# A change to a kernel

A Trainium2 kernel in Tile. Each change is traced through the code before it is run; then its result is given, and at the end why.

## The inputs

The reference program's inputs, by name, type and shape:

~~~text
x: float32 [64, 64, 128]
ctx_1024: float32 [64, 64, 128]
mask_BxSx1_ff1: float32 [64, 64, 1]
mask_BxSx1024_bf0: bool [64, 64, 128]
mask_Bx1xSxS2_if1: int32 [64, 1, 64, 64]
mask_Bx1xSxS2_ik0: int32 [64, 1, 64, 64]
L0_xattn_content_bias: float32 [16, 64]
L0_xattn_position_bias: float32 [16, 64]
L0_xattn_Wq: float32 [128, 1024]
L0_xattn_Wk: float32 [128, 1024]
L0_xattn_Wv: float32 [128, 1024]
L0_xattn_Wr: float32 [128, 1024]
L0_xattn_Wo: float32 [1024, 128]
L0_xattn_ln1_g: float32 [128]
L0_xattn_ln1_b: float32 [128]
L0_xattn_W1: float32 [128, 512]
L0_xattn_b1: float32 [512]
L0_xattn_W2: float32 [512, 128]
L0_xattn_b2: float32 [128]
L0_xattn_ln2_g: float32 [128]
L0_xattn_ln2_b: float32 [128]
L1_xattn_msa_Wv: float32 [8, 8]
L1_xattn_msa_Wk: float32 [8, 8]
L1_xattn_msa_Wq: float32 [8, 8]
L1_xattn_msa_Wo: float32 [128, 128]
L1_xattn_msa_bo: float32 [128]
L1_xattn_ca_Wv: float32 [8, 8]
L1_xattn_ca_Wk: float32 [8, 8]
L1_xattn_ca_Wq: float32 [8, 8]
L1_xattn_ca_Wo: float32 [128, 128]
L1_xattn_ca_bo: float32 [128]
L1_xattn_ff_W1: float32 [512, 128]
L1_xattn_ff_b1: float32 [512]
L1_xattn_ff_W2: float32 [128, 512]
L1_xattn_ff_b2: float32 [128]
L1_xattn_ln1_g: float32 [128]
L1_xattn_ln1_b: float32 [128]
L1_xattn_ln2_g: float32 [128]
L1_xattn_ln2_b: float32 [128]
L1_xattn_ln3_g: float32 [128]
L1_xattn_ln3_b: float32 [128]
L2_xattn_Wt: float32 [128, 128]
L2_xattn_bt: float32 [128]
L2_xattn_Wv: float32 [128, 128]
L2_xattn_bv: float32 [128]
L2_xattn_Wg: float32 [128, 256]
L2_xattn_bg: float32 [128]
L2_xattn_gamma: float32 [128]
L2_xattn_beta: float32 [128]
L3_xattn_sa_ln_g: float32 [128]
L3_xattn_sa_ln_b: float32 [128]
L3_xattn_sa_in_w: float32 [384, 128]
L3_xattn_sa_in_b: float32 [384]
L3_xattn_sa_out_w: float32 [128, 128]
L3_xattn_sa_out_b: float32 [128]
L3_xattn_ca_q_ln_g: float32 [128]
L3_xattn_ca_q_ln_b: float32 [128]
L3_xattn_ca_kv_ln_g: float32 [128]
L3_xattn_ca_kv_ln_b: float32 [128]
L3_xattn_ca_in_w: float32 [384, 128]
L3_xattn_ca_in_b: float32 [384]
L3_xattn_ca_out_w: float32 [128, 128]
L3_xattn_ca_out_b: float32 [128]
L3_xattn_moe_ln_g: float32 [128]
L3_xattn_moe_ln_b: float32 [128]
L3_xattn_router_w: float32 [8, 128]
L3_xattn_router_b: float32 [8]
L3_xattn_e_fc1_w: float32 [8, 512, 128]
L3_xattn_e_fc1_b: float32 [8, 512]
L3_xattn_e_fc2_w: float32 [8, 128, 512]
L3_xattn_e_fc2_b: float32 [8, 128]
~~~

## The kernel

This version passes the check below. Parts that the changes do not touch are left out, as marked.

~~~python
from contextlib import ExitStack
import concourse.bass as bass
import concourse.tile as tile
from concourse import mybir
from concourse.masks import make_identity
from concourse._compat import with_exitstack
F32 = mybir.dt.float32
I32 = mybir.dt.int32
U8 = mybir.dt.uint8
AF = mybir.ActivationFunctionType
ALU = mybir.AluOpType
AX = mybir.AxisListType
P = 128
B = 64
S = 64
D = 128
NB = 8
T = NB * S
NBLK = T // P
NG = B // NB
SB = 4
NP = 8
NE = 8
NFC = 4
NEG = -1.0e30
EPS = 1e-5
_C = {}
_n = 0
for _name, _w in [
    ("cb", 8), ("pb", 8), ("l0_b1", 4), ("npm", 32), ("l1_b1", 4), ("bt", 1), ("bv", 1),
    ("sa_g", 1), ("sa_b", 1), ("cq_g", 1), ("cq_b", 1), ("ckv_g", 1), ("ckv_b", 1),
    ("moe_g", 1), ("moe_b", 1), ("sa_in_b", 3), ("ca_in_b", 3), ("fc1_b", 32),
]:
    _C[_name] = (_n, _n + _w)
    _n += _w
NCOL = _n
_ROWS = [
# ... lines 38 to 42 left out
_R = {name: i * P for i, name in enumerate(_ROWS)}
_RB = len(_ROWS) * P
NROW = _RB + NE
@with_exitstack
def kernel_body(ctx: ExitStack, tc: tile.TileContext, a: dict, out: bass.AP):
    nc = tc.nc
    const = ctx.enter_context(tc.tile_pool(name="const", bufs=1))
    work = ctx.enter_context(tc.tile_pool(name="work", bufs=2))
    dram = ctx.enter_context(tc.tile_pool(name="dram", bufs=3, space=bass.MemoryType.DRAM))
    psc = ctx.enter_context(tc.tile_pool(name="psc", bufs=1, space=bass.MemoryType.PSUM))
    psm = ctx.enter_context(tc.tile_pool(name="psm", bufs=3, space=bass.MemoryType.PSUM))
    psa = ctx.enter_context(tc.tile_pool(name="psa", bufs=1, space=bass.MemoryType.PSUM))
    def ctile(shape, name, dtype=F32):
        return const.tile(shape, dtype, tag=name, name=name)
    def wtile(shape, tag, bufs, dtype=F32):
        return work.tile(shape, dtype, tag=tag, bufs=bufs, name=tag)
    def pmm(name="mm"):
        return psm.tile([P, 512], F32, tag="mm", name=name)
    def psco(k):
        return psc.tile([P, 512], F32, tag=f"sc{k}", name=f"sc{k}")
    def v3(ap, n):
        return ap.rearrange("p (a b) -> p a b", a=n)
    def last(ap, n):
        return ap.unsqueeze(2).to_broadcast([ap.shape[0], ap.shape[1], n])
    def mid(ap, n):
        return ap.unsqueeze(1).to_broadcast([ap.shape[0], n, ap.shape[1]])
    kvs = {}
    def load_group(g):
        kv = wtile([P, NB, 2, S], "kv", 2)
        for j, name in ((1, "xT"), (0, "ctxT")):
            nc.sync.dma_start(
                kv[:, :, j, :],
                a[name][:, g * T : (g + 1) * T].rearrange("d (b i) -> d b i", i=S),
            )
        m8 = wtile([P, NBLK, P], "m8", 2, U8)
        nc.sync.dma_start(
            m8,
            a["mask0"][g * NB : (g + 1) * NB].rearrange("(k b) q j -> (b q) k j", b=2),
        )
        kvs[g] = (kv, m8)
    cols = ctile([P, NCOL], "cols")
    nc.sync.dma_start(cols, a["cols"])
    def col(name, i=0):
        at = _C[name][0] + i
        return cols[:, at : at + 1]
    wq0 = ctile([P, 1024], "wq0")
    wk0 = ctile([P, 1024], "wk0")
    wv0 = ctile([P, 1024], "wv0")
    nc.sync.dma_start(wq0, a["wq0"])
    load_group(0)
    nc.scalar.dma_start(wk0, a["wk0"])
    nc.scalar.dma_start(wv0, a["wv0"])
    wo0 = ctile([P, NP, D], "wo0")
    w1_0 = ctile([P, 512], "w1_0")
    w2_0 = ctile([P, NFC, D], "w2_0")
    rows = ctile([P, NROW], "rows")
    bd_small = ctile([P, 6, 8], "bd_small")
    bd = ctile([P, 6, P], "bd")
    wo1 = ctile([P, 2, D], "wo1")
    ff1 = ctile([P, 512], "ff1")
    ff2 = ctile([P, NFC, D], "ff2")
    w2l = ctile([P, 4, D], "w2l")
    in3 = ctile([P, 2, 3 * D], "in3")
    wo3 = ctile([P, 2, D], "wo3")
    rw = ctile([P, NE], "rw")
    fc2b = ctile([NE, D], "fc2b")
    rT = ctile([P, NP, P], "rT")
    wr0 = [wtile([P, 512], "h1", 6) for _ in range(2)]
    peT = wtile([P, P], "z", 2)
    nc.scalar.dma_start(peT, a["peT"])
    for h in range(2):
        nc.scalar.dma_start(wr0[h], a["wr0"][:, h * 512 : (h + 1) * 512])
    nc.scalar.dma_start(wo0, a["wo0"].rearrange("(p c) d -> c p d", c=P))
    nc.scalar.dma_start(w1_0, a["w1_0"])
    nc.scalar.dma_start(w2_0, a["w2_0"].rearrange("(f c) d -> c f d", c=P))
    nc.scalar.dma_start(rows, a["rows"].to_broadcast([P, NROW]))
    nc.scalar.dma_start(bd_small, a["bd"])
    nc.scalar.dma_start(wo1, a["wo1"])
    nc.scalar.dma_start(ff1, a["ff1"])
    nc.scalar.dma_start(ff2, a["ff2"].rearrange("(f c) d -> c f d", c=P))
    nc.scalar.dma_start(w2l, a["w2l"])
    nc.scalar.dma_start(in3, a["in3"])
    nc.scalar.dma_start(wo3, a["wo3"])
    nc.scalar.dma_start(rw, a["rw"])
    nc.scalar.dma_start(fc2b, a["fc2b"])
    for h in range(2):
        pr = pmm("pr")
        for k in range(4):
            ks = slice(k * P, (k + 1) * P)
            nc.tensor.matmul(pr[:, ks], lhsT=wr0[h][:, ks], rhs=peT, start=True, stop=True)
        nc.vector.tensor_copy(rT[:, 4 * h : 4 * h + 4, :], v3(pr[:, :], 4))
    def row(name, n=P):
        at = _R[name] if name != "rb" else _RB
        return rows[:, at : at + n]
    ident = ctile([P, P], "ident")
    make_identity(nc, ident[:, :])
    hm = ctile([P, 16], "hm")
    nc.vector.tensor_reduce(
        hm, ident.rearrange("p (h e) -> p h e", e=8), axis=AX.X, op=ALU.add
    )
    m4 = ctile([P, 4], "m4")
    nc.vector.tensor_reduce(
        m4, hm.rearrange("p (g j) -> p j g", j=4), axis=AX.X, op=ALU.add
    )
    for i in range(6):
        nc.vector.tensor_tensor(
            bd[:, i, :].rearrange("p (h e) -> p h e", e=8),
            mid(bd_small[:, i, :], 16),
            last(hm[:, :], 8),
            ALU.mult,
        )
    nhalf = ctile([P, NBLK], "nhalf")
    nc.gpsimd.memset(nhalf, -0.5)
    desc = ctile([P, NE], "desc")
    for e in range(NE):
        nc.gpsimd.memset(desc[:, e : e + 1], float(NE - e))
    bqm = ctile([P, 2, 4], "bqm")
    for i, name in enumerate(("sa_in_b", "ca_in_b")):
        nc.vector.tensor_scalar(bqm[:, i, :], m4, col(name), None, ALU.mult)
    vb = ctile([P, NB, 8, 18], "vb")
    nc.gpsimd.memset(vb, 0.0)
    nc.gpsimd.memset(vb[0:64, :, :, 8:9], 1.0)
    nc.gpsimd.memset(vb[64:128, :, :, 17:18], 1.0)
    def transpose4(src):
        pt = pmm("tr4")
        for k in range(NBLK):
            nc.tensor.transpose(pt[:, k * P : (k + 1) * P], src[:, k * P : (k + 1) * P], ident)
        return pt
    def turned(src, tag="T", bufs=3, engine="scalar"):
        pt = transpose4(src)
        t = wtile([P, T], tag, bufs)
        if engine == "scalar":
            nc.scalar.copy(t, pt)
        else:
            nc.vector.tensor_copy(t, pt)
        return t
    def normalise(dst, src, npm=None):
        st = wtile([P, NBLK, 6], "st6", 2)
        mv = wtile([P, NBLK, 2], "mv", 2)
        rs = wtile([P, NBLK], "rs", 2)
        for k in range(NBLK):
            nc.vector.bn_stats(st[:, k, :], src[:, k * P : (k + 1) * P])
        for k in range(NBLK):
            nc.vector.bn_aggr(mv[:, k, :], st[:, k, :])
        nc.vector.tensor_scalar(
            rs, mv[:, :, 1:2].rearrange("p a b -> p (a b)"), EPS, None, ALU.add
        )
        nc.gpsimd.tensor_tensor(rs, rs, nhalf, ALU.pow)
        if npm is not None:
            nc.gpsimd.tensor_tensor(rs, rs, npm, ALU.mult)
        for k in range(NBLK):
            nc.vector.tensor_scalar(
                dst[:, k * P : (k + 1) * P],
                src[:, k * P : (k + 1) * P],
                mv[:, k, 0:1],
                rs[:, k : k + 1],
                ALU.subtract,
                ALU.mult,
            )
    def affine(dst, src, g, b, npm=None):
        nc.gpsimd.tensor_tensor(v3(dst[:, :], NBLK), v3(src[:, :], NBLK), mid(row(g), NBLK), ALU.mult)
        if npm is None:
            nc.gpsimd.tensor_tensor(v3(dst[:, :], NBLK), v3(dst[:, :], NBLK), mid(row(b), NBLK), ALU.add)
        else:
            for k in range(NBLK):
                nc.vector.scalar_tensor_tensor(
                    dst[:, k * P : (k + 1) * P], row(b), npm[:, k : k + 1],
                    dst[:, k * P : (k + 1) * P], op0=ALU.mult, op1=ALU.add,
                )
    def add_row(t, name):
        nc.gpsimd.tensor_tensor(v3(t[:, :], NBLK), v3(t[:, :], NBLK), mid(row(name), NBLK), ALU.add)
    def project(srcT, w):
        ps = pmm("proj")
        nc.tensor.matmul(ps if srcT.ndim == 2 else v3(ps[:, :], NB), lhsT=w, rhs=srcT, start=True, stop=True)
        return ps
    def tokens_by(srcT, w, n=1):
        ps = pmm("tok")
        for k in range(NBLK):
            for c in range(n):
                nc.tensor.matmul(
                    ps[:, k * P : (k + 1) * P],
                    lhsT=srcT(c)[:, k * P : (k + 1) * P],
                    rhs=w(c),
                    start=(c == 0),
                    stop=(c == n - 1),
                )
        return ps
    def feed_forward(srcT, w1, b1, w2):
        hs = []
        for c in range(NFC):
            ps = project(srcT, w1[:, c * P : (c + 1) * P])
            h = wtile([P, T], "h1", 6)
            if c % 2:
                nc.scalar.activation(h, ps, AF.Relu, bias=col(b1, c))
            else:
                nc.vector.tensor_scalar(h, ps, col(b1, c), 0.0, ALU.add, ALU.max)
            hs.append(h)
        return tokens_by(lambda c: hs[c], lambda c: w2[:, c, :], NFC)
    def small_heads(qT, kvT, wq, wk, wv, wo, scale, bias=None, maskb=None):
        psq = project(qT, wq)
        qv = wtile([P, NB, 2, 2, S], "qv", 1)
# ... lines 244 to 259 left out
        kT = wtile([P, T], "kT1", 2)
# ... lines 261 to 286 left out
        for hb in range(2):
# ... lines 288 to 325 left out
                pT = wtile([P, 512], "pT", 5)
# ... lines 327 to 332 left out
            for i in range(4):
                b = 4 * hb + i
                qp = slice(64 * (b % 2), 64 * (b % 2) + 64)
                for g in range(4):
                    for s2 in range(2):
                        at = (i // 2) * 144 + (2 * g + s2) * 18
                        nc.tensor.matmul(
                            av[qp, at : at + 18],
                            lhsT=pTs[g][:, i * P + s2 * S : i * P + (s2 + 1) * S],
                            rhs=vb[:, b, 2 * g + s2, :],
                            start=True,
                            stop=True,
                        )
            av4 = av[:, 0:288].rearrange("p (k c) -> p k c", c=9)
            rec = wtile([P, 32], "rec", 2)
            nc.vector.reciprocal(rec, av4[:, :, 8:9].rearrange("p k c -> p (k c)"))
            nc.vector.tensor_tensor(
                o[:, hb * 256 : (hb + 1) * 256].rearrange("p (k c) -> p k c", c=8),
                av4[:, :, 0:8],
                last(rec[:, :], 8),
                ALU.mult,
            )
        oT = turned(o)
        return tokens_by(lambda c: oT, lambda c: wo)
    def l0_front(g, p, kv, maskb):
        cs = slice(p * P, (p + 1) * P)
        psq = project(kv[:, :, 1, :], wq0[:, cs])
        qc = wtile([P, T], "qc", 2)
        qp = wtile([P, T], "qp", 2)
        nc.scalar.activation(qp, psq, AF.Identity, bias=col("pb", p))
        nc.vector.tensor_scalar(qc, psq, col("cb", p), None, ALU.add)
        pbd = [psco(2), psco(3)]
        for k in range(NBLK):
            for r in range(2):
                rp = slice(64 * r, 64 * r + 64)
                nc.tensor.matmul(
                    pbd[r][:, k * P : (k + 1) * P],
                    lhsT=qp[rp, k * P : (k + 1) * P],
                    rhs=rT[rp, p, :],
                    start=True,
                    stop=True,
                )
        st = wtile([P, 8, P + 1], "stage", 1)
        nc.gpsimd.memset(st[:, :, 0:1], 0.0)
        nc.vector.tensor_copy(st[:, 0:4, 1 : P + 1], v3(pbd[0][:, :], 4))
        nc.scalar.copy(st[:, 4:8, 1 : P + 1], v3(pbd[1][:, :], 4))
        scr = dram.tile([8, P * (P + 1)], F32, tag="scr", name="scr")
        nc.sync.dma_start(scr.rearrange("k (p c) -> p k c", c=P + 1), st)
        sk = wtile([P, 8, P], "skew", 2)
        for b2 in range(2):
            at = b2 * S * (P + 1) + S
            nc.sync.dma_start(
                sk[64 * b2 : 64 * b2 + 64, :, :],
                scr[:, at : at + S * P].rearrange("k (i j) -> i k j", j=P),
            )
        kT = wtile([P, NB, P], "kT0", 2)
        v = wtile([P, NB, P], "v0", 2)
        for hb in range(2):
            hs = slice(4 * hb, 4 * hb + 4)
            psk = pmm("psk")
            nc.tensor.matmul(
                psk, lhsT=wk0[:, cs], rhs=kv[:, hs, :, :].rearrange("p b c i -> p (b c i)"),
                start=True, stop=True,
            )
            if hb:
                nc.vector.tensor_copy(kT[:, hs, :], v3(psk[:, :], 4))
            else:
                nc.scalar.copy(kT[:, hs, :], v3(psk[:, :], 4))
            psv = pmm("psv0")
            for i in range(4):
                nc.tensor.matmul(
                    psv[:, i * P : (i + 1) * P],
                    lhsT=kv[:, 4 * hb + i, :, :].rearrange("p c i -> p (c i)"),
                    rhs=wv0[:, cs],
                    start=True,
                    stop=True,
                )
            if hb:
                nc.scalar.copy(v[:, hs, :], v3(psv[:, :], 4))
            else:
                nc.vector.tensor_copy(v[:, hs, :], v3(psv[:, :], 4))
        for r in range(2):
            nc.gpsimd.tensor_tensor(sk[:, 4 * r : 4 * r + 4, :], sk[:, 4 * r : 4 * r + 4, :], maskb, ALU.add)
        return qc, kT, v, sk
    def l0_back(p, qc, kT, v, sk, acc):
        psc2 = [psco(0), psco(1)]
        for b in range(NB):
            for r in range(2):
                rp = slice(64 * r, 64 * r + 64)
                bp = slice(64 * (b % 2), 64 * (b % 2) + 64)
                nc.tensor.matmul(
                    psc2[r][bp, (b // 2) * P : (b // 2 + 1) * P],
                    lhsT=qc[rp, b * S : (b + 1) * S],
                    rhs=kT[rp, b, :],
                    start=True,
                    stop=True,
                )
        av = pmm("av0")
        for r in range(2):
            s = wtile([P, NBLK, P], "s", 5)
            nm = wtile([P, NBLK], "nm", 4)
            sm = wtile([P, NBLK], "sm", 4)
            nc.vector.tensor_tensor(s, v3(psc2[r][:, :], 4), sk[:, 4 * r : 4 * r + 4, :], ALU.add)
            nc.vector.tensor_reduce(nm, s, axis=AX.X, op=ALU.max, negate=True)
            nc.vector.tensor_scalar(nm, nm, 0.125, None, ALU.mult)
            for k in range(NBLK):
                nc.scalar.activation(
                    s[:, k, :], s[:, k, :], AF.Exp, scale=0.125,
                    bias=nm[:, k : k + 1], accum_out=sm[:, k : k + 1],
                )
            nc.vector.reciprocal(sm, sm)
            nc.gpsimd.tensor_tensor(s, s, last(sm[:, :], P), ALU.mult)
            pt = pmm("pt0")
            for k in range(NBLK):
                nc.tensor.transpose(pt[:, k * P : (k + 1) * P], s[:, k, :], ident)
            pT = wtile([P, T], "pT", 5)
            if r:
                nc.vector.tensor_copy(pT, pt)
            else:
                nc.scalar.copy(pT, pt)
            rp = slice(64 * r, 64 * r + 64)
            for b in range(NB):
                nc.tensor.matmul(
                    av[rp, b * S : (b + 1) * S],
                    lhsT=v[:, b, rp],
                    rhs=pT[:, b * S : (b + 1) * S],
                    start=True,
                    stop=True,
                )
        cx = wtile([P, T], "cx", 2)
        nc.vector.tensor_copy(cx, av)
        nc.tensor.matmul(acc, lhsT=wo0[:, p, :], rhs=cx, start=(p == 0), stop=(p == NP - 1))
    def layer0(g, kv, m8):
        maskb = wtile([P, NBLK, P], "mb0", 1)
        nc.vector.tensor_scalar(maskb, m8, NEG, None, ALU.mult)
        npm = cols[:, _C["npm"][0] + NBLK * g : _C["npm"][0] + NBLK * (g + 1)]
        acc = psa.tile([P, T], F32, tag="acc", name="acc")
        front = l0_front(g, 0, kv, maskb)
        for p in range(NP):
            ahead = l0_front(g, p + 1, kv, maskb) if p + 1 < NP else None
            l0_back(p, *front, acc)
            front = ahead
        zT = wtile([P, T], "T", 3)
        nc.vector.tensor_tensor(
            v3(zT[:, :], NB), v3(acc[:, :], NB), kv[:, :, 1, :], ALU.add
        )
        pz = transpose4(zT)
        o1 = wtile([P, T], "res", 3)
        normalise(o1, pz, npm)
        affine(o1, o1, "l0_g1", "l0_be1", npm)
        o1T = turned(o1)
        pf = feed_forward(o1T, w1_0, "l0_b1", w2_0)
        add_row(o1, "l0_b2")
        z = wtile([P, T], "z", 2)
        nc.vector.tensor_tensor(z, pf, o1, ALU.add)
        normalise(z, z, npm)
        x1 = wtile([P, T], "res", 3)
        affine(x1, z, "l0_g2", "l0_be2", npm)
        return x1
    def residual_ln(ps, x, bo, g, b):
        add_row(x, bo)
        z = wtile([P, T], "z", 2)
        nc.vector.tensor_tensor(z, ps, x, ALU.add)
        normalise(z, z)
        y = wtile([P, T], "res", 3)
        affine(y, z, g, b)
        return y
    def load_mask(g, name):
        mi = wtile([P, NB, S], "mi", 1, I32)
        for s2 in range(2):
            nc.sync.dma_start(
                mi[64 * s2 : 64 * s2 + 64, :, :],
                a[name][g * NB : (g + 1) * NB].rearrange("b o q k -> q (b o) k"),
            )
        mb = wtile([P, NB, S], "mb", 2)
        nc.vector.tensor_scalar(mb, mi, 0.0, NEG, ALU.is_equal, ALU.mult)
        return mb
    def layer1(g, x1, kv):
        mself = load_mask(g, "mask_tgt")
        mcross = load_mask(g, "mask_src")
        sc = 1.0 / float(D) ** 0.5
        xT = turned(x1)
        ps = small_heads(
            xT[:, :], v3(xT[:, :], NB), bd[:, 2, :], bd[:, 1, :], bd[:, 0, :], wo1[:, 0, :], sc, maskb=mself
        )
        y = residual_ln(ps, x1, "msa_bo", "l1_g1", "l1_be1")
        yT = turned(y)
        ps = small_heads(
            yT[:, :], kv[:, :, 0, :], bd[:, 5, :], bd[:, 4, :], bd[:, 3, :], wo1[:, 1, :], sc, maskb=mcross
        )
        y2 = residual_ln(ps, y, "ca_bo", "l1_g2", "l1_be2")
        y2T = turned(y2)
        ps = feed_forward(y2T, ff1, "l1_b1", ff2)
        return residual_ln(ps, y2, "ff_b2", "l1_g3", "l1_be3")
    def layer2(x2, kv):
        wt, wv, wgt, wgv = (w2l[:, i, :] for i in range(4))
        x2T = turned(x2)
        pool = wtile([P, NB], "pool", 1)
        nc.vector.tensor_reduce(pool, kv[:, :, 0, :], axis=AX.X, op=ALU.add)
        nc.vector.tensor_scalar(pool, pool, 1.0 / S, None, ALU.mult)
        pv = pmm("pv")
        nc.tensor.matmul(pv[0:NB, 0:D], lhsT=pool, rhs=wv, start=True, stop=True)
        vp = wtile([NB, D], "vp", 1)
        nc.vector.tensor_tensor(vp, pv[0:NB, 0:D], row("l2_bv")[0:NB, :], ALU.add)
        pv2 = pmm("pv2")
        nc.tensor.matmul(pv2[:, 0:NB], lhsT=wv, rhs=pool, start=True, stop=True)
        vpT = wtile([P, NB], "vpT", 1)
        nc.vector.tensor_scalar(vpT, pv2[:, 0:NB], col("bv"), None, ALU.add)
        ptp = project(x2T, wt)
        tpT = wtile([P, T], "T", 3)
        nc.scalar.activation(tpT, ptp, AF.Identity, bias=col("bt"))
        pa = pmm("pa")
        nc.tensor.matmul(pa[0:NB, :], lhsT=vpT, rhs=tpT, start=True, stop=True)
        eye = last(ident[0:NB, 0:NB], S)
        rwd = wtile([NB, NB, S], "rwd", 1)
        nc.vector.tensor_tensor(rwd, v3(pa[0:NB, :], NB), eye, ALU.mult)
        ag = wtile([NB, S], "ag", 1)
        nc.vector.tensor_reduce(ag, rwd.rearrange("p b l -> p l b"), axis=AX.X, op=ALU.add)
        am = wtile([NB, 2], "am", 1)
        nc.vector.tensor_reduce(am[:, 0:1], ag, axis=AX.X, op=ALU.max)
        nc.vector.tensor_scalar(ag, ag, am[:, 0:1], None, ALU.subtract)
        nc.scalar.activation(ag, ag, AF.Exp, scale=2.0, accum_out=am[:, 1:2])
        nc.vector.reciprocal(am[:, 1:2], am[:, 1:2])
        nc.vector.tensor_scalar(ag, ag, am[:, 1:2], None, ALU.mult)
        nc.vector.tensor_tensor(rwd, mid(ag[:, :], NB), eye, ALU.mult)
        rw2 = rwd.rearrange("p b l -> p (b l)")
        pw = pmm("pw")
        nc.tensor.matmul(pw, lhsT=vp, rhs=rw2, start=True, stop=True)
        wvT = wtile([P, T], "T", 3)
        nc.scalar.copy(wvT, pw)
        pw2 = pmm("pw2")
        for k in range(NBLK):
            nc.tensor.matmul(
                pw2[:, k * P : (k + 1) * P], lhsT=rw2[:, k * P : (k + 1) * P], rhs=vp, start=True, stop=True
            )
        wvt = wtile([P, T], "wvt", 1)
        nc.scalar.copy(wvt, pw2)
        pg = tokens_by(lambda c: (tpT, wvT)[c], lambda c: (wgt, wgv)[c], 2)
        gt = wtile([P, T], "z", 2)
        nc.vector.tensor_tensor(v3(gt[:, :], NBLK), v3(pg[:, :], NBLK), mid(row("l2_bg"), NBLK), ALU.add)
        nc.scalar.activation(gt, gt, AF.Tanh, scale=0.5)
        nc.vector.tensor_scalar(gt, gt, 0.5, 0.5, ALU.mult, ALU.add)
        nc.gpsimd.tensor_tensor(gt, gt, wvt, ALU.mult)
        nc.vector.tensor_tensor(gt, gt, x2, ALU.add)
        normalise(gt, gt)
        y = wtile([P, T], "res", 3)
        affine(y, gt, "l2_ga", "l2_be")
        return y
    def ln_turned(src, g, b, tag="T", bufs=3):
        z = wtile([P, T], "z", 2)
        normalise(z, src)
        pt = transpose4(z)
        t = wtile([P, T], tag, bufs)
        nc.scalar.activation(t, pt, AF.Identity, scale=col(g), bias=col(b))
        return t
    def layer3(x3, kv):
        sc = 1.0 / float(8) ** 0.5
        qT = ln_turned(x3, "sa_g", "sa_b")
        ps = small_heads(
            qT[:, :], v3(qT[:, :], NB), in3[:, 0, 0:D], in3[:, 0, D : 2 * D], in3[:, 0, 2 * D :],
            wo3[:, 0, :], sc, bias=(0, "sa_in_b", "sa_bv"),
        )
        add_row(x3, "sa_ob")
        x4 = wtile([P, T], "res", 3)
        nc.vector.tensor_tensor(x4, ps, x3, ALU.add)
        ctxT = wtile([P, T], "T", 3)
        nc.gpsimd.tensor_copy(v3(ctxT[:, :], NB), kv[:, :, 0, :])
        pc = transpose4(ctxT)
        kvT = ln_turned(pc, "ckv_g", "ckv_b")
        qT = ln_turned(x4, "cq_g", "cq_b")
        ps = small_heads(
            qT[:, :], v3(kvT[:, :], NB), in3[:, 1, 0:D], in3[:, 1, D : 2 * D], in3[:, 1, 2 * D :],
            wo3[:, 1, :], sc, bias=(1, "ca_in_b", "ca_bv"),
        )
        add_row(x4, "ca_ob")
        x5 = wtile([P, T], "x5", SB)
        nc.vector.tensor_tensor(x5, ps, x4, ALU.add)
        hT = ln_turned(x5, "moe_g", "moe_b", "hT", SB)
        gates = router(hT)
        pgt = pmm("pgt")
        for k in range(NBLK):
            nc.tensor.transpose(pgt[0:NE, k * P : (k + 1) * P], gates[:, k, :], ident)
        gT = wtile([NE, T], "gT", 1)
        nc.vector.tensor_copy(gT, pgt[0:NE, :])
        pb = tokens_by(lambda c: gT, lambda c: fc2b)
        nc.vector.tensor_tensor(x5, pb, x5, ALU.add)
        return x5, hT, gates
    def router(hT):
        pl = pmm("pl")
        for k in range(NBLK):
            nc.tensor.matmul(
                pl[:, k * NE : (k + 1) * NE], lhsT=hT[:, k * P : (k + 1) * P], rhs=rw, start=True, stop=True
            )
        lg = wtile([P, NBLK, NE], "lg", 1)
        nc.vector.tensor_tensor(lg, v3(pl[:, 0 : NBLK * NE], NBLK), mid(row("rb", NE), NBLK), ALU.add)
        tops, hots = [], []
        cand = wtile([P, NBLK, NE], "cand", 1)
        ci = wtile([P, NBLK], "ci", 1)
        for n in range(2):
            top = wtile([P, NBLK], f"top{n}", 1)
            hot = wtile([P, NBLK, NE], f"hot{n}", 1)
            nc.vector.tensor_reduce(top, lg, axis=AX.X, op=ALU.max)
            nc.vector.tensor_tensor(cand, lg, last(top[:, :], NE), ALU.is_equal)
            nc.vector.tensor_tensor(cand, cand, mid(desc[:, :], NBLK), ALU.mult)
            nc.vector.tensor_reduce(ci, cand, axis=AX.X, op=ALU.max)
            nc.vector.tensor_tensor(hot, cand, last(ci[:, :], NE), ALU.is_equal)
            if n == 0:
                nc.vector.scalar_tensor_tensor(lg, hot, NEG, lg, op0=ALU.mult, op1=ALU.add)
            tops.append(top)
            hots.append(hot)
        e2 = wtile([P, NBLK], "e2", 1)
        g1 = wtile([P, NBLK], "g1", 1)
        nc.vector.tensor_tensor(e2, tops[1], tops[0], ALU.subtract)
        nc.scalar.activation(e2, e2, AF.Exp)
        nc.vector.tensor_scalar(g1, e2, 1.0, None, ALU.add)
        nc.vector.reciprocal(g1, g1)
        nc.vector.tensor_tensor(e2, e2, g1, ALU.mult)
        gates = wtile([P, NBLK, NE], "gates", SB)
        nc.vector.tensor_tensor(gates, hots[0], last(g1[:, :], NE), ALU.mult)
        nc.vector.tensor_tensor(hots[1], hots[1], last(e2[:, :], NE), ALU.mult)
        nc.vector.tensor_tensor(gates, gates, hots[1], ALU.add)
        return gates
    def experts(groups, done):
        for e in range(NE):
            f1 = wtile([P, 512], "fc1", 2)
            f2 = wtile([P, NFC, D], "fc2", 2)
            nc.sync.dma_start(f1, a["fc1"][e])
            nc.sync.dma_start(f2, a["fc2"][e].rearrange("(f c) d -> c f d", c=P))
            for g in groups:
                x5, hT, gates = done[g]
                hs = []
                for c in range(NFC):
                    ps = project(hT, f1[:, c * P : (c + 1) * P])
                    h = wtile([P, T], "h1", 6)
                    nc.scalar.activation(h, ps, AF.Gelu, bias=col("fc1_b", e * NFC + c))
                    hs.append(h)
                po = tokens_by(lambda c: hs[c], lambda c: f2[:, c, :], NFC)
                for k in range(NBLK):
                    ks = slice(k * P, (k + 1) * P)
                    nc.vector.scalar_tensor_tensor(
                        x5[:, ks], po[:, ks], gates[:, k, e : e + 1], x5[:, ks], op0=ALU.mult, op1=ALU.add
                    )
                if e == NE - 1:
                    nc.sync.dma_start(
                        out[g * NBLK : (g + 1) * NBLK].rearrange("k p d -> p k d"), v3(x5[:, :], NBLK)
                    )
    for sb in range(NG // SB):
        groups = range(sb * SB, (sb + 1) * SB)
        done = {}
        for g in groups:
            if g + 1 < NG:
                load_group(g + 1)
            kv, m8 = kvs.pop(g)
            x1 = layer0(g, kv, m8)
            x2 = layer1(g, x1, kv)
            x3 = layer2(x2, kv)
            done[g] = layer3(x3, kv)
        experts(groups, done)
def kernel(**inputs):
    import numpy as np
    import concourse.bacc as _bacc
    from concourse.bass_utils import run_bass_kernel_spmd as _run
    i = {k: np.asarray(v) for k, v in inputs.items()}
    L0, L1, L2, L3 = ({k[9:]: v for k, v in i.items() if k.startswith(f"L{n}_xattn_")} for n in range(4))
    def by_part(v):
        return np.asarray(v).reshape(-1, P).T
    c = {
        "cb": by_part(L0["content_bias"]), "pb": by_part(L0["position_bias"]),
        "l0_b1": by_part(L0["b1"]), "npm": by_part(i["mask_BxSx1_ff1"]),
        "l1_b1": by_part(L1["ff_b1"]), "bt": by_part(L2["bt"]), "bv": by_part(L2["bv"]),
        "sa_g": by_part(L3["sa_ln_g"]), "sa_b": by_part(L3["sa_ln_b"]),
        "cq_g": by_part(L3["ca_q_ln_g"]), "cq_b": by_part(L3["ca_q_ln_b"]),
        "ckv_g": by_part(L3["ca_kv_ln_g"]), "ckv_b": by_part(L3["ca_kv_ln_b"]),
        "moe_g": by_part(L3["moe_ln_g"]), "moe_b": by_part(L3["moe_ln_b"]),
        "sa_in_b": by_part(L3["sa_in_b"]), "ca_in_b": by_part(L3["ca_in_b"]),
        "fc1_b": by_part(L3["e_fc1_b"]),
# ... lines 709 to 722 left out
    arrays = {
# ... lines 724 to 733 left out
        "bd": np.stack([np.tile(L1[n].T, (16, 1)) for n in names], axis=1),
# ... lines 735 to 744 left out
    aps = {
        k[3:]: nc.dram_tensor(k, v.shape, mybir.dt.from_np(v.dtype), kind="ExternalInput").ap()
        for k, v in arrays.items()
    }
    out = nc.dram_tensor("out_0", (B * S // P, P, D), F32, kind="ExternalOutput").ap()
# ... lines 750 to 754 left out
~~~

## The check

Each version is built for the chip and then run in the instruction-level simulator with its race detector on. The run must end, and the outputs must be finite and agree with the reference within bounds. A version can fail by a data race, a semaphore race, a deadlock, NaN or inf, wrong values, a read of memory that it has not written, or a refusal by the build. The simulator fills memory that was never written with NaN and refuses most reads of bytes that still belong to an earlier tile. Tile gives a tile its slot at its first write; tiles of one tag take their slots in the order in which the code first writes them, while other ready work may be reordered; a deadlock over slots is found when the kernel is built. The race detector takes semaphore waits and drains, with what follows from them, as order. Queue order serves between TensorE's matmuls and transposes, except in the row-tile case below; on another engine it does not order a compute instruction's write after an earlier compute instruction's read, whatever the distance. It also counts as data races, when nothing orders them, two engines on one PSUM bank and 32-partition quadrant, reads included; two matmuls from different row tiles of one tiling mode into one bank and quadrant; and two Pool instructions in which different Q7 cores both read or both write the same 16 partitions, the cores being counted from each operand's start partition. A wait on an engine's compute instruction covers its earlier compute instructions. Most reads of SBUF or PSUM bytes last written under another tensor's name are refused, padding included.

## Change 1, to the kernel above

~~~diff
--- before.py
+++ after.py
@@ -18,7 +18,6 @@
 T = NB * S
 NBLK = T // P
 NG = B // NB
-SB = 4
 NP = 8
 NE = 8
 NFC = 4
@@ -47,54 +46,50 @@
 def kernel_body(ctx: ExitStack, tc: tile.TileContext, a: dict, out: bass.AP):
     nc = tc.nc
     const = ctx.enter_context(tc.tile_pool(name="const", bufs=1))
-    work = ctx.enter_context(tc.tile_pool(name="work", bufs=2))
-    dram = ctx.enter_context(tc.tile_pool(name="dram", bufs=3, space=bass.MemoryType.DRAM))
-    psc = ctx.enter_context(tc.tile_pool(name="psc", bufs=1, space=bass.MemoryType.PSUM))
-    psm = ctx.enter_context(tc.tile_pool(name="psm", bufs=3, space=bass.MemoryType.PSUM))
-    psa = ctx.enter_context(tc.tile_pool(name="psa", bufs=1, space=bass.MemoryType.PSUM))
+    dram = ctx.enter_context(tc.tile_pool(name="dram", bufs=4, space=bass.MemoryType.DRAM))
+    pools = {}
     def ctile(shape, name, dtype=F32):
         return const.tile(shape, dtype, tag=name, name=name)
     def wtile(shape, tag, bufs, dtype=F32):
-        return work.tile(shape, dtype, tag=tag, bufs=bufs, name=tag)
+        return pools["work"].tile(shape, dtype, tag=tag, bufs=bufs, name=tag)
     def pmm(name="mm"):
-        return psm.tile([P, 512], F32, tag="mm", name=name)
+        return pools["psm"].tile([P, 512], F32, tag="mm", name=name)
     def psco(k):
-        return psc.tile([P, 512], F32, tag=f"sc{k}", name=f"sc{k}")
+        return pools["psc"].tile([P, 512], F32, tag=f"sc{k}", name=f"sc{k}")
+    class stage:
+        def __init__(self, name, **psum):
+            self.name, self.psum = name, psum
+        def __enter__(self):
+            self.stack = ExitStack()
+            enter = self.stack.enter_context
+            pools["work"] = enter(tc.tile_pool(name=f"{self.name}_work", bufs=2))
+            for k, n in self.psum.items():
+                pools[k] = enter(tc.tile_pool(name=f"{self.name}_{k}", bufs=n, space=bass.MemoryType.PSUM))
+        def __exit__(self, *e):
+            self.stack.close()
     def v3(ap, n):
         return ap.rearrange("p (a b) -> p a b", a=n)
     def last(ap, n):
         return ap.unsqueeze(2).to_broadcast([ap.shape[0], ap.shape[1], n])
     def mid(ap, n):
         return ap.unsqueeze(1).to_broadcast([ap.shape[0], n, ap.shape[1]])
-    kvs = {}
-    def load_group(g):
-        kv = wtile([P, NB, 2, S], "kv", 2)
+    cols = ctile([P, NCOL], "cols")
+    nc.sync.dma_start(cols, a["cols"])
+    def col(name, i=0):
+        at = _C[name][0] + i
+        return cols[:, at : at + 1]
+    def load_kv(g):
+        kv = wtile([P, NB, 2, S], "kv", 3)
         for j, name in ((1, "xT"), (0, "ctxT")):
             nc.sync.dma_start(
                 kv[:, :, j, :],
                 a[name][:, g * T : (g + 1) * T].rearrange("d (b i) -> d b i", i=S),
             )
-        m8 = wtile([P, NBLK, P], "m8", 2, U8)
-        nc.sync.dma_start(
-            m8,
-            a["mask0"][g * NB : (g + 1) * NB].rearrange("(k b) q j -> (b q) k j", b=2),
-        )
-        kvs[g] = (kv, m8)
-    cols = ctile([P, NCOL], "cols")
-    nc.sync.dma_start(cols, a["cols"])
-    def col(name, i=0):
-        at = _C[name][0] + i
-        return cols[:, at : at + 1]
-    wq0 = ctile([P, 1024], "wq0")
-    wk0 = ctile([P, 1024], "wk0")
-    wv0 = ctile([P, 1024], "wv0")
-    nc.sync.dma_start(wq0, a["wq0"])
-    load_group(0)
-    nc.scalar.dma_start(wk0, a["wk0"])
-    nc.scalar.dma_start(wv0, a["wv0"])
-    wo0 = ctile([P, NP, D], "wo0")
-    w1_0 = ctile([P, 512], "w1_0")
-    w2_0 = ctile([P, NFC, D], "w2_0")
+        return kv
+    def load_ctx(g):
+        ct = wtile([P, NB, S], "ctx", 3)
+        nc.sync.dma_start(ct, a["ctxT"][:, g * T : (g + 1) * T].rearrange("d (b i) -> d b i", i=S))
+        return ct
     rows = ctile([P, NROW], "rows")
     bd_small = ctile([P, 6, 8], "bd_small")
     bd = ctile([P, 6, P], "bd")
@@ -106,31 +101,17 @@
     wo3 = ctile([P, 2, D], "wo3")
     rw = ctile([P, NE], "rw")
     fc2b = ctile([NE, D], "fc2b")
-    rT = ctile([P, NP, P], "rT")
-    wr0 = [wtile([P, 512], "h1", 6) for _ in range(2)]
-    peT = wtile([P, P], "z", 2)
-    nc.scalar.dma_start(peT, a["peT"])
-    for h in range(2):
-        nc.scalar.dma_start(wr0[h], a["wr0"][:, h * 512 : (h + 1) * 512])
-    nc.scalar.dma_start(wo0, a["wo0"].rearrange("(p c) d -> c p d", c=P))
-    nc.scalar.dma_start(w1_0, a["w1_0"])
-    nc.scalar.dma_start(w2_0, a["w2_0"].rearrange("(f c) d -> c f d", c=P))
-    nc.scalar.dma_start(rows, a["rows"].to_broadcast([P, NROW]))
-    nc.scalar.dma_start(bd_small, a["bd"])
-    nc.scalar.dma_start(wo1, a["wo1"])
-    nc.scalar.dma_start(ff1, a["ff1"])
-    nc.scalar.dma_start(ff2, a["ff2"].rearrange("(f c) d -> c f d", c=P))
-    nc.scalar.dma_start(w2l, a["w2l"])
-    nc.scalar.dma_start(in3, a["in3"])
-    nc.scalar.dma_start(wo3, a["wo3"])
-    nc.scalar.dma_start(rw, a["rw"])
-    nc.scalar.dma_start(fc2b, a["fc2b"])
-    for h in range(2):
-        pr = pmm("pr")
-        for k in range(4):
-            ks = slice(k * P, (k + 1) * P)
-            nc.tensor.matmul(pr[:, ks], lhsT=wr0[h][:, ks], rhs=peT, start=True, stop=True)
-        nc.vector.tensor_copy(rT[:, 4 * h : 4 * h + 4, :], v3(pr[:, :], 4))
+    def load_constants():
+        nc.scalar.dma_start(rows, a["rows"].to_broadcast([P, NROW]))
+        nc.scalar.dma_start(bd_small, a["bd"])
+        nc.scalar.dma_start(wo1, a["wo1"])
+        nc.scalar.dma_start(ff1, a["ff1"])
+        nc.scalar.dma_start(ff2, a["ff2"].rearrange("(f c) d -> c f d", c=P))
+        nc.scalar.dma_start(w2l, a["w2l"])
+        nc.scalar.dma_start(in3, a["in3"])
+        nc.scalar.dma_start(wo3, a["wo3"])
+        nc.scalar.dma_start(rw, a["rw"])
+        nc.scalar.dma_start(fc2b, a["fc2b"])
     def row(name, n=P):
         at = _R[name] if name != "rb" else _RB
         return rows[:, at : at + n]
@@ -143,6 +124,10 @@
     m4 = ctile([P, 4], "m4")
     nc.vector.tensor_reduce(
         m4, hm.rearrange("p (g j) -> p j g", j=4), axis=AX.X, op=ALU.add
+    )
+    cbd = ctile([P, NP], "cbd")
+    nc.vector.tensor_tensor(
+        cbd, cols[:, _C["cb"][0] : _C["cb"][1]], cols[:, _C["pb"][0] : _C["pb"][1]], ALU.subtract
     )
     for i in range(6):
         nc.vector.tensor_tensor(
@@ -354,13 +339,14 @@
             )
         oT = turned(o)
         return tokens_by(lambda c: oT, lambda c: wo)
-    def l0_front(g, p, kv, maskb):
+    def l0_rel(w, g, p, kv, maskb):
+        wq0, wk0, wv0, wo0, rT = w
         cs = slice(p * P, (p + 1) * P)
         psq = project(kv[:, :, 1, :], wq0[:, cs])
-        qc = wtile([P, T], "qc", 2)
         qp = wtile([P, T], "qp", 2)
+        qc = wtile([P, T], "qc", 4)
         nc.scalar.activation(qp, psq, AF.Identity, bias=col("pb", p))
-        nc.vector.tensor_scalar(qc, psq, col("cb", p), None, ALU.add)
+        nc.vector.tensor_scalar(qc, qp, cbd[:, p : p + 1], None, ALU.add)
         pbd = [psco(2), psco(3)]
         for k in range(NBLK):
             for r in range(2):
@@ -372,21 +358,27 @@
                     start=True,
                     stop=True,
                 )
-        st = wtile([P, 8, P + 1], "stage", 1)
+        st = wtile([P, 8, P + 1], "stage", 3)
         nc.gpsimd.memset(st[:, :, 0:1], 0.0)
         nc.vector.tensor_copy(st[:, 0:4, 1 : P + 1], v3(pbd[0][:, :], 4))
         nc.scalar.copy(st[:, 4:8, 1 : P + 1], v3(pbd[1][:, :], 4))
         scr = dram.tile([8, P * (P + 1)], F32, tag="scr", name="scr")
         nc.sync.dma_start(scr.rearrange("k (p c) -> p k c", c=P + 1), st)
-        sk = wtile([P, 8, P], "skew", 2)
+        sk = wtile([P, 8, P], "skew", 4)
         for b2 in range(2):
             at = b2 * S * (P + 1) + S
             nc.sync.dma_start(
                 sk[64 * b2 : 64 * b2 + 64, :, :],
                 scr[:, at : at + S * P].rearrange("k (i j) -> i k j", j=P),
             )
-        kT = wtile([P, NB, P], "kT0", 2)
-        v = wtile([P, NB, P], "v0", 2)
+        for r in range(2):
+            nc.gpsimd.tensor_tensor(sk[:, 4 * r : 4 * r + 4, :], sk[:, 4 * r : 4 * r + 4, :], maskb, ALU.add)
+        return qc, sk
+    def l0_kv(w, p, kv):
+        wq0, wk0, wv0, wo0, rT = w
+        cs = slice(p * P, (p + 1) * P)
+        kT = wtile([P, NB, P], "kT0", 3)
+        v = wtile([P, NB, P], "v0", 3)
         for hb in range(2):
             hs = slice(4 * hb, 4 * hb + 4)
             psk = pmm("psk")
@@ -411,10 +403,8 @@
                 nc.scalar.copy(v[:, hs, :], v3(psv[:, :], 4))
             else:
                 nc.vector.tensor_copy(v[:, hs, :], v3(psv[:, :], 4))
-        for r in range(2):
-            nc.gpsimd.tensor_tensor(sk[:, 4 * r : 4 * r + 4, :], sk[:, 4 * r : 4 * r + 4, :], maskb, ALU.add)
-        return qc, kT, v, sk
-    def l0_back(p, qc, kT, v, sk, acc):
+        return kT, v
+    def l0_soft(qc, kT, sk):
         psc2 = [psco(0), psco(1)]
         for b in range(NB):
             for r in range(2):
@@ -427,9 +417,9 @@
                     start=True,
                     stop=True,
                 )
-        av = pmm("av0")
+        out = []
         for r in range(2):
-            s = wtile([P, NBLK, P], "s", 5)
+            s = wtile([P, NBLK, P], "s", 6)
             nm = wtile([P, NBLK], "nm", 4)
             sm = wtile([P, NBLK], "sm", 4)
             nc.vector.tensor_tensor(s, v3(psc2[r][:, :], 4), sk[:, 4 * r : 4 * r + 4, :], ALU.add)
@@ -442,42 +432,97 @@
                 )
             nc.vector.reciprocal(sm, sm)
             nc.gpsimd.tensor_tensor(s, s, last(sm[:, :], P), ALU.mult)
+            out.append(s)
+        return out
+    def l0_out(w, p, ss, v, acc):
+        wq0, wk0, wv0, wo0, rT = w
+        pTs = []
+        for r in range(2):
             pt = pmm("pt0")
             for k in range(NBLK):
-                nc.tensor.transpose(pt[:, k * P : (k + 1) * P], s[:, k, :], ident)
-            pT = wtile([P, T], "pT", 5)
+                nc.tensor.transpose(pt[:, k * P : (k + 1) * P], ss[r][:, k, :], ident)
+            pT = wtile([P, T], "pT", 4)
             if r:
                 nc.vector.tensor_copy(pT, pt)
             else:
                 nc.scalar.copy(pT, pt)
-            rp = slice(64 * r, 64 * r + 64)
-            for b in range(NB):
+            pTs.append(pT)
+        av = pmm("av0")
+        for b in range(NB):
+            for r in range(2):
+                rp = slice(64 * r, 64 * r + 64)
                 nc.tensor.matmul(
                     av[rp, b * S : (b + 1) * S],
                     lhsT=v[:, b, rp],
-                    rhs=pT[:, b * S : (b + 1) * S],
+                    rhs=pTs[r][:, b * S : (b + 1) * S],
                     start=True,
                     stop=True,
                 )
         cx = wtile([P, T], "cx", 2)
         nc.vector.tensor_copy(cx, av)
         nc.tensor.matmul(acc, lhsT=wo0[:, p, :], rhs=cx, start=(p == 0), stop=(p == NP - 1))
-    def layer0(g, kv, m8):
-        maskb = wtile([P, NBLK, P], "mb0", 1)
-        nc.vector.tensor_scalar(maskb, m8, NEG, None, ALU.mult)
+    def first_layer():
+        wq0 = wtile([P, 1024], "wq0", 1)
+        wk0 = wtile([P, 1024], "wk0", 1)
+        wv0 = wtile([P, 1024], "wv0", 1)
+        wo0 = wtile([P, NP, D], "wo0", 1)
+        rT = wtile([P, NP, P], "rT", 1)
+        w1_0 = wtile([P, 512], "w1_0", 1)
+        w2_0 = wtile([P, NFC, D], "w2_0", 1)
+        wr0 = [wtile([P, 512], "h1", 6) for _ in range(2)]
+        peT = wtile([P, P], "z", 2)
+        nc.sync.dma_start(wq0, a["wq0"])
+        nc.scalar.dma_start(peT, a["peT"])
+        for h in range(2):
+            nc.scalar.dma_start(wr0[h], a["wr0"][:, h * 512 : (h + 1) * 512])
+        nc.scalar.dma_start(wk0, a["wk0"])
+        nc.scalar.dma_start(wv0, a["wv0"])
+        nc.scalar.dma_start(wo0, a["wo0"].rearrange("(p c) d -> c p d", c=P))
+        nc.scalar.dma_start(w1_0, a["w1_0"])
+        nc.scalar.dma_start(w2_0, a["w2_0"].rearrange("(f c) d -> c f d", c=P))
+        load_constants()
+        for h in range(2):
+            pr = pmm("pr")
+            for k in range(4):
+                ks = slice(k * P, (k + 1) * P)
+                nc.tensor.matmul(pr[:, ks], lhsT=wr0[h][:, ks], rhs=peT, start=True, stop=True)
+            nc.vector.tensor_copy(rT[:, 4 * h : 4 * h + 4, :], v3(pr[:, :], 4))
+        w = (wq0, wk0, wv0, wo0, rT)
+        n, held, groups = NG * NP, {}, {}
+        for t in range(-3, n):
+            if t >= 0:
+                g, p = divmod(t, NP)
+                if p == 0:
+                    groups[g]["acc"] = pools["psa"].tile([P, T], F32, tag="acc", name="acc")
+                qc, sk, kT, v, ss = held.pop(t)
+                l0_out(w, p, ss, v, groups[g]["acc"])
+                if p == NP - 1:
+                    x1s[g] = l0_end(g, groups[g]["kv"], groups[g]["acc"], w1_0, w2_0)
+            if 0 <= t + 1 < n:
+                qc, sk, kT, v = held[t + 1]
+                held[t + 1] = (qc, sk, kT, v, l0_soft(qc, kT, sk))
+            if 0 <= t + 2 < n:
+                g, p = divmod(t + 2, NP)
+                held[t + 2] += l0_kv(w, p, groups[g]["kv"])
+            if t + 3 < n:
+                g, p = divmod(t + 3, NP)
+                if p == 0:
+                    m8 = wtile([P, NBLK, P], "m8", 2, U8)
+                    maskb = wtile([P, NBLK, P], "mb0", 2)
+                    groups[g] = {"kv": load_kv(g), "maskb": maskb}
+                    nc.sync.dma_start(
+                        m8, a["mask0"][g * NB : (g + 1) * NB].rearrange("(k b) q j -> (b q) k j", b=2)
+                    )
+                    nc.vector.tensor_scalar(maskb, m8, NEG, None, ALU.mult)
+                held[t + 3] = l0_rel(w, g, p, groups[g]["kv"], groups[g]["maskb"])
+    def l0_end(g, kv, acc, w1_0, w2_0):
         npm = cols[:, _C["npm"][0] + NBLK * g : _C["npm"][0] + NBLK * (g + 1)]
-        acc = psa.tile([P, T], F32, tag="acc", name="acc")
-        front = l0_front(g, 0, kv, maskb)
-        for p in range(NP):
-            ahead = l0_front(g, p + 1, kv, maskb) if p + 1 < NP else None
-            l0_back(p, *front, acc)
-            front = ahead
         zT = wtile([P, T], "T", 3)
         nc.vector.tensor_tensor(
             v3(zT[:, :], NB), v3(acc[:, :], NB), kv[:, :, 1, :], ALU.add
         )
         pz = transpose4(zT)
-        o1 = wtile([P, T], "res", 3)
+        o1 = wtile([P, T], "res", 2)
         normalise(o1, pz, npm)
         affine(o1, o1, "l0_g1", "l0_be1", npm)
         o1T = turned(o1)
@@ -486,7 +531,7 @@
         z = wtile([P, T], "z", 2)
         nc.vector.tensor_tensor(z, pf, o1, ALU.add)
         normalise(z, z, npm)
-        x1 = wtile([P, T], "res", 3)
+        x1 = ctile([P, T], f"x{g}")
         affine(x1, z, "l0_g2", "l0_be2", npm)
         return x1
     def residual_ln(ps, x, bo, g, b):
@@ -518,7 +563,7 @@
         y = residual_ln(ps, x1, "msa_bo", "l1_g1", "l1_be1")
         yT = turned(y)
         ps = small_heads(
-            yT[:, :], kv[:, :, 0, :], bd[:, 5, :], bd[:, 4, :], bd[:, 3, :], wo1[:, 1, :], sc, maskb=mcross
+            yT[:, :], kv, bd[:, 5, :], bd[:, 4, :], bd[:, 3, :], wo1[:, 1, :], sc, maskb=mcross
         )
         y2 = residual_ln(ps, y, "ca_bo", "l1_g2", "l1_be2")
         y2T = turned(y2)
@@ -528,7 +573,7 @@
         wt, wv, wgt, wgv = (w2l[:, i, :] for i in range(4))
         x2T = turned(x2)
         pool = wtile([P, NB], "pool", 1)
-        nc.vector.tensor_reduce(pool, kv[:, :, 0, :], axis=AX.X, op=ALU.add)
+        nc.vector.tensor_reduce(pool, kv, axis=AX.X, op=ALU.add)
         nc.vector.tensor_scalar(pool, pool, 1.0 / S, None, ALU.mult)
         pv = pmm("pv")
         nc.tensor.matmul(pv[0:NB, 0:D], lhsT=pool, rhs=wv, start=True, stop=True)
@@ -585,7 +630,7 @@
         t = wtile([P, T], tag, bufs)
         nc.scalar.activation(t, pt, AF.Identity, scale=col(g), bias=col(b))
         return t
-    def layer3(x3, kv):
+    def layer3(g, x3, kv):
         sc = 1.0 / float(8) ** 0.5
         qT = ln_turned(x3, "sa_g", "sa_b")
         ps = small_heads(
@@ -595,9 +640,7 @@
         add_row(x3, "sa_ob")
         x4 = wtile([P, T], "res", 3)
         nc.vector.tensor_tensor(x4, ps, x3, ALU.add)
-        ctxT = wtile([P, T], "T", 3)
-        nc.gpsimd.tensor_copy(v3(ctxT[:, :], NB), kv[:, :, 0, :])
-        pc = transpose4(ctxT)
+        pc = transpose4(kv.rearrange("p b i -> p (b i)"))
         kvT = ln_turned(pc, "ckv_g", "ckv_b")
         qT = ln_turned(x4, "cq_g", "cq_b")
         ps = small_heads(
@@ -605,10 +648,14 @@
             wo3[:, 1, :], sc, bias=(1, "ca_in_b", "ca_bv"),
         )
         add_row(x4, "ca_ob")
-        x5 = wtile([P, T], "x5", SB)
+        x5 = x1s[g]
         nc.vector.tensor_tensor(x5, ps, x4, ALU.add)
-        hT = ln_turned(x5, "moe_g", "moe_b", "hT", SB)
-        gates = router(hT)
+        hT = pools["mid"].tile([P, T], F32, tag=f"hT{g}", name=f"hT{g}")
+        z = wtile([P, T], "z", 2)
+        normalise(z, x5)
+        pt = transpose4(z)
+        nc.scalar.activation(hT, pt, AF.Identity, scale=col("moe_g"), bias=col("moe_b"))
+        gates = router(g, hT)
         pgt = pmm("pgt")
         for k in range(NBLK):
             nc.tensor.transpose(pgt[0:NE, k * P : (k + 1) * P], gates[:, k, :], ident)
@@ -617,7 +664,7 @@
         pb = tokens_by(lambda c: gT, lambda c: fc2b)
         nc.vector.tensor_tensor(x5, pb, x5, ALU.add)
         return x5, hT, gates
-    def router(hT):
+    def router(g, hT):
         pl = pmm("pl")
         for k in range(NBLK):
             nc.tensor.matmul(
@@ -647,7 +694,7 @@
         nc.vector.tensor_scalar(g1, e2, 1.0, None, ALU.add)
         nc.vector.reciprocal(g1, g1)
         nc.vector.tensor_tensor(e2, e2, g1, ALU.mult)
-        gates = wtile([P, NBLK, NE], "gates", SB)
+        gates = pools["mid"].tile([P, NBLK, NE], F32, tag=f"gates{g}", name=f"gates{g}")
         nc.vector.tensor_tensor(gates, hots[0], last(g1[:, :], NE), ALU.mult)
         nc.vector.tensor_tensor(hots[1], hots[1], last(e2[:, :], NE), ALU.mult)
         nc.vector.tensor_tensor(gates, gates, hots[1], ALU.add)
@@ -676,18 +723,22 @@
                     nc.sync.dma_start(
                         out[g * NBLK : (g + 1) * NBLK].rearrange("k p d -> p k d"), v3(x5[:, :], NBLK)
                     )
-    for sb in range(NG // SB):
-        groups = range(sb * SB, (sb + 1) * SB)
-        done = {}
-        for g in groups:
+    x1s = {}
+    with stage("l0", psc=1, psm=3, psa=1):
+        first_layer()
+    pools["mid"] = ctx.enter_context(tc.tile_pool(name="mid", bufs=1))
+    done = {}
+    with stage("att", psc=1, psm=4):
+        ctxs = {0: load_ctx(0)}
+        for g in range(NG):
             if g + 1 < NG:
-                load_group(g + 1)
-            kv, m8 = kvs.pop(g)
-            x1 = layer0(g, kv, m8)
-            x2 = layer1(g, x1, kv)
-            x3 = layer2(x2, kv)
-            done[g] = layer3(x3, kv)
-        experts(groups, done)
+                ctxs[g + 1] = load_ctx(g + 1)
+            ct = ctxs.pop(g)
+            x2 = layer1(g, x1s[g], ct)
+            x3 = layer2(x2, ct)
+            done[g] = layer3(g, x3, ct)
+    with stage("moe", psm=6):
+        experts(range(NG), done)
 def kernel(**inputs):
     import numpy as np
     import concourse.bacc as _bacc
~~~

### Trace

1. Hunks in order.
 - `SB` is removed. The single `work`, `psc`, `psm` and `psa` pools give way to a `pools` dict and a class `stage`; DRAM `bufs` goes from 3 to 4.
 - `load_group` splits into `load_kv` (tag `kv`, 3 slots) and `load_ctx` (tag `ctx`, 3 slots). The layer-0 weights leave `const`.
 - The loads of `rows`, `bd_small`, `wo1`, `ff1`, `ff2`, `w2l`, `in3`, `wo3`, `rw`, `fc2b` move into `load_constants()`.
 - `cbd` is new (content bias minus position bias). `l0_front` and `l0_back` become `l0_rel`, `l0_kv`, `l0_soft`, `l0_out`, with new slot counts.
 - `first_layer` pipelines 64 steps over t from -3. `l0_end` puts x1 in const tag `x{g}`.
 - Layers 1 to 3 take `ct` of shape [P, NB, S]. `x5` reuses `x1s[g]`; `hT{g}` and `gates{g}` live in pool `mid`. The driver runs three stages.

2. PSUM banks. Stage `l0`: tags sc0 to sc3 with one slot each is 4, `mm` 3, `acc` 1, in all 8 banks of 2 KiB. Stage `att`: 4 + 4 = 8. Stage `moe`: 6. No stage passes 8.

3. SBUF in stage `l0`, which is close to the limit.
 - Const: cols 104*4 = 416; bd_small 192; bd 3072; wo1 1024; ff1, ff2, w2l 6144; in3 3072; wo3 1024; rw 32; fc2b 512; ident 512; vb 8*8*18*4 = 4608; x0 to x7 16384; small tiles about 200.
 - The `_ROWS` list is left out; the names used in printed code, with `sa_bv` and `ca_bv`, come to 22, giving 22*512 + 32 = 11296. Const is then about 48,500.
 - Work: kv 12288, m8 1024, mb0 4096, qp 4096, qc 8192, stage 12384, skew 16384, kT0 12288, v0 12288, s 12288, pT 8192, cx 4096, three projections 12288, wo0 4096, rT 4096, w1_0 and w2_0 4096, h1 12288, z 4096, T 6144, res 4096, statistics about 500. That is about 159,300.
 - The total is about 207,800 against about 208 KiB. It fits by about 5 KB if the row count holds.

4. Pool nesting. `mid` is entered on `ctx` after stage `l0` has closed and before `att` opens, so the nesting is a stack. `x{g}` is a const tag first named while the `l0` pools are open; its bytes are counted in step 3. Layer 1 reads `x1s[g]` after `l0_end` has written it through `affine`.

5. The new operand `cbd`. It reads `cols[:, cb]` and `cols[:, pb]`; `nc.sync.dma_start(cols, a["cols"])` is written earlier. Both columns are SBUF fp32 starting at partition 0, legal on Vector. Value: `qc = qp + (cb - pb)` with `qp = psq + pb` gives psq + cb up to rounding. The read of bank `psq` by Vector also disappears. Correct.

6. The pipeline, first trips.
 - t=-3: only `t + 3 = 0`; group 0 is made and `held[0] = (qc, sk)`.
 - t=-2: `held[0] += l0_kv` gives four entries; rel(1).
 - t=-1: `qc, sk, kT, v = held[0]`, soft makes five; kv(1); rel(2).
 - t=0: `held.pop(0)` has five entries, `acc` is made, out(0), soft(1), kv(2), rel(3).
 - Middle, t=5: out(5) uses group 0, rel(8) creates group 1; t=7 calls `l0_end(0)`, then soft(8).
 - Last, t=63: out(63) and `l0_end(7)`; the other guards fail. Every index is produced before it is taken.

7. Do slots deadlock? `qc` is first written in rel(t+3) and last read in soft(t+1): rel(4) takes the slot of 0, whose reader soft(0) came earlier. `kT0` with 3 slots: kv(3) at t=1 takes slot 0, read by soft(0) at t=-1. `v0`: out(0) at t=0 precedes kv(3). `skew`: rel(4) at t=1 follows soft(0). `s`, 2 per step and 6 slots: s of 3 is written at t=2, after out(0). `kv`, 3 slots: group 3 starts at t=21, and `l0_end(0)` was at t=7. `acc`: group 1 is written at t=8, after `zT` read it at t=7. In `l0_out`, two `pt0` and one `av0` use the 3 `mm` slots, and both `pt0` are copied out before later claims. No cycle.

8. PE tiles in `l0_out`: `av[rp, ...]` with `lhsT=v[:, b, rp]` uses K=128 and different column halves, so no two different row tiles meet. Soft and rel keep the old operand patterns: row half r goes to bank `psc2[r]` or `pbd[r]`, one bank per row half.

9. Moved reads: each constant loaded in `load_constants` needs its write before its first read.
 - `rows` is read in `l0_end` and later; wo1, ff1, in3 and the rest in `att`. `load_constants()` runs inside `first_layer` before the t loop, so those hold.
 - `bd_small` is different. The unchanged top-level loop runs `nc.vector.tensor_tensor(bd[:, i, :]..., mid(bd_small[:, i, :], 16), last(hm[:, :], 8), ALU.mult)` for i = 0..5.
 - In the old code `nc.scalar.dma_start(bd_small, a["bd"])` stood above that loop. In the new code that line is the second of `load_constants`, called only from `first_layer()`, which is called at the bottom under `with stage("l0", ...)`.

10. Could anything else write `bd_small` before the loop? Its tag is its own, in `const` with bufs=1, and the only printed writer is that DMA. Between `ctile([P, 6, 8], "bd_small")` and the loop come `make_identity`, the reductions to hm and m4, and `cbd`; none touches it. Might the scheduler move the DMA ahead? In program order the read comes first, so the DMA is a write after a read and must wait for it; reordering covers only other ready work. All six multiplies read 8 columns each of unwritten bytes. The operand would be bytes that hold the NaN fill, and `bd` feeds the projections of layer 1.

11. Remaining places. `layer1` passes `ct` [P, NB, S] where `kv[:, :, 0, :]` stood, the same shape. `transpose4(kv.rearrange("p b i -> p (b i)"))` yields [P, 512], contiguous. `x5 = x1s[g]`: the last read of x1 is in `residual_ln` of layer 1, well before. `hT` and `gates` have a tag per group, so the experts read live tiles. The omitted lines of `small_heads` are partly unseen and add nothing to this finding.

12. Weighing. Space is tight but seems to fit, the slots rotate freely, and the pipeline indices are sound. The certain fault is the read of `bd_small` before its only write, on every schedule. It is met at the very start of the kernel, ahead of any NaN in an output. Because the slot comes with the first write, the build might instead stall on it, but the nature of the fault is a read of memory never written. Forecast: failure as an unwritten read.

Verdict before the run: it reads memory that it has not written, or goes out of bounds (chance of passing: 3 in 100).

### Result

The version read memory that it had not written, or went out of bounds.

~~~text
RuntimeError: Attempt to read data for sbuf tensor bd_small_63 (id: 8) accessed memory that's uninitialized
~~~

## Trying a fix

Steps 9 and 10 already found this fault: the message's uninitialized `bd_small_63` (id 8) is their `bd_small`, read by the `bd` loop before its only load. A repair must put that load above the loop; the other constants in `load_constants` have no printed read before it runs.

~~~diff
--- before.py
+++ after.py
@@ -102,7 +102,7 @@
     rw = ctile([P, NE], "rw")
     fc2b = ctile([NE, D], "fc2b")
+    nc.scalar.dma_start(bd_small, a["bd"])
     def load_constants():
         nc.scalar.dma_start(rows, a["rows"].to_broadcast([P, NROW]))
-        nc.scalar.dma_start(bd_small, a["bd"])
         nc.scalar.dma_start(wo1, a["wo1"])
         nc.scalar.dma_start(ff1, a["ff1"])
~~~

The DMA now stands before the six multiplies, so Tile makes them wait for it and `bd` holds real weights. No tile, slot or bank is added, and the failing version already got through the build, so space and slots should hold. The remaining risk is a fault in the new pipeline, in the stage boundaries or in left-out lines of `small_heads`, which the early stop could have hidden. The printed indices and slots look sound, so a pass is likely. Chance of passing: 87 in 100.

The patched version passed the check.

The pass confirms that `bd` now waits for its operand, and that the three stages, the pipeline and the `mid` tiles hold up in the simulator; the patched version was not run on a chip. The patch cures the fault and adds no more order than the multiplies need. It gives up nothing but the place of one load inside `load_constants`. No other printed top-level read stands ahead of its load.

## Why change 1 failed

A read can wait only for writes issued before it in program order; a write that comes later in the code must wait for the read instead. The rule comes from the kernel's order. Before the change the load stood at top level above the loop, which protected the multiplies.

A chip would be harmed too: by the code's order the multiplies take whatever SBUF holds, and `bd` feeds the projections of both `small_heads` calls in `layer1`. Not run on a chip.

The trace in hindsight. Step 9 decided it, by finding the top-level `bd` loop ahead of the only call of `load_constants()`; step 10 ruled out another printed writer and a helpful reordering. Recounted: 104 columns, 22 rows giving 11,296 bytes, const about 48,500, work about 159,300, total about 207,800 against about 208 KiB. The row count rests on the left-out `_ROWS` lines. The pass of the patched version settles that stage `l0` fits and that the pipeline's slots do not deadlock, since it keeps both. Step 12's possible build stall was a guess; the simulator was reached and refused the read.

To carry over. When loads are gathered into a helper that is called later, list every statement that reads those tiles, at top level or in a function, and check that each still comes after its load in program order.
